# A change to a kernel

A Trainium2 kernel in raw Bass. Each change is traced through the code before it is run; then its result is given, and at the end why.

## The inputs

From the reference program:

~~~python
kernel_name = 'mk_prb_d2_jaxref_r8_7fa0b8'
~~~

The reference program's inputs, by name, type and shape:

~~~text
L0_attn_x: float32 [8, 512, 128]
L0_attn_Wk: float32 [128, 128]
L0_attn_Wq: float32 [128, 128]
L0_attn_Wv: float32 [128, 128]
L0_attn_Wo: float32 [128, 128]
L0_attn_bo: float32 [128]
L0_attn_kln_w: float32 [8]
L0_attn_kln_b: float32 [8]
L0_attn_qln_w: float32 [8]
L0_attn_qln_b: float32 [8]
L0_ffn_norm_gamma: float32 [128]
L0_ffn_slot_norm_gamma: float32 [128]
L0_ffn_slot_embeds: float32 [8, 64, 128]
L0_ffn_w1: float32 [8, 128, 512]
L0_ffn_b1: float32 [8, 512]
L0_ffn_w2: float32 [8, 512, 128]
L0_ffn_b2: float32 [8, 128]
L1_attn_w_q12: float32 [128, 256]
L1_attn_w_k12: float32 [128, 256]
L1_attn_w_v: float32 [128, 128]
L1_attn_lambda_q1: float32 [128]
L1_attn_lambda_k1: float32 [128]
L1_attn_lambda_q2: float32 [128]
L1_attn_lambda_k2: float32 [128]
L1_ffn_ln1_weight: float32 [128]
L1_ffn_ln1_bias: float32 [128]
L1_ffn_ln2_weight: float32 [128]
L1_ffn_ln2_bias: float32 [128]
L1_ffn_qkv_weight: float32 [256, 128]
L1_ffn_proj_weight: float32 [128, 128]
L1_ffn_router_weight: float32 [128, 8]
L1_ffn_moe_w1: float32 [8, 128, 512]
L1_ffn_moe_w2: float32 [8, 512, 128]
~~~

## The kernel

This version passes the check below. Parts that the changes do not touch are left out, as marked.

~~~python
from contextlib import ExitStack
import concourse.bass as bass
from concourse import mybir
ALU = mybir.AluOpType
ACT = mybir.ActivationFunctionType
F32 = mybir.dt.float32
F32R = mybir.dt.float32r
BF16 = mybir.dt.bfloat16
X = mybir.AxisListType.X
P = 128
B, T, D = 8, 512, 128
NT = T // P
TILES = B * NT
H, HD = 16, 8
# ... lines 15 to 21 left out
class Chain:
    def __init__(self, eng, sem):
        self.eng, self.sem, self.start, self.n, self.it, self.per = eng, sem, 0, 0, 0, 0
    def loop(self, it, per):
        self.start, self.n, self.it, self.per = self.start + self.n, 0, it, per
    def end_loop(self, times):
        assert self.n == self.per, (self.n, self.per)
        self.start, self.n, self.it, self.per = self.start + times * self.per, 0, 0, 0
    def link(self, ins):
        self.n += 1
        ins.then_inc(self.sem, 1)
        self.eng.wait_ge(self.sem, self.it * self.per + (self.start + self.n))
def at(half, par, per, n):
    return half * (2 * per) + (par * per + n)
# ... lines 36 to 56 stand in the diff
NDM = len(DMISC)
DBEFORE = {name: n + 1 for n, name in enumerate(DMISC)}
DBEFORE.update({name: DMISC.index(name) + 2 for name in ("Y", "T0", "T1", "T2", "T3")})
SEEN = ((0, 3, 4, 7), (1, 2, 5, 6))
def build(nc, x_in, wqkv_in, wo_in, bo_in, qlnw_in, qlnb_in, klnw_in, klnb_in, gam_in, sgam_in, slots_in,
# ... lines 62 to 64 left out
    with ctx:
        def sb(name, shape, dt=F32, at=None):
            return (at or ctx).enter_context(nc.sbuf_tensor(name, shape, dt))
        def sem(name):
            return ctx.enter_context(nc.semaphore(name))
        pair01 = [ctx.enter_context(nc.psum_tensor(f"banks{i}", [P, 2, 512], F32)) for i in range(4)]
        bank = [pair01[i // 2][:, i % 2, :] for i in range(8)]
        banks2 = [pair01[i][:] for i in range(3)]
        x = sb("x", [P, TILES, D])
        ident = sb("ident", [P, P])
# ... lines 75 to 78 left out
        wo = sb("wo", [P, D])
# ... lines 80 to 108 left out
        identb = Bm("identb", [P, P], BF16)
        mask_q, mask_k = Bm("mask_q", [P, P], BF16), Bm("mask_k", [P, P], BF16)
# ... lines 111 to 113 left out
        qs, ks = Bm("qs", [P, 2, NT, H * SL], F32R), Bm("ks", [P, 2, NT, H * SL], F32R)
        vp = Bm("vp", [P, 2, NT, H * SL])
        kt_ = Bm("kt", [P, 2, T], F32R)
        kp = Bm("kp", [P, NG, G, T], F32R)
        qt1, qt2 = Bm("qt1", [P, 2, T], F32R), Bm("qt2", [P, 2, T], F32R)
        mneg = Bm("mneg", [P, 2, NT, G])
        pt = Bm("pt", [P, 2, G, T])
        ot = Bm("ot", [P, 2, T])
        orc = Bm("orc", [P, NT, G])
        atok = Bm("atok", [P, NT, D])
        aT = Bm("aT", [P, T])
        B_in, B_const = sem("B_ln_in"), sem("B_constants")
        B_qk, B_bo = sem("B_qk_split"), sem("B_bo_added")
        B_mf, B_me = sem("B_misc_full"), sem("B_misc_empty")
        B_kp = [sem(f"B_kp{i}") for i in range(NG)]
# ... lines 129 to 142 stand in the diff
        gam, sgam = C("gam", [P, D]), C("sgam", [P, D])
        se, sn = C("se", [P, 4, D]), C("sn", [P, 4, D])
        sns = C("sns", [P, 4, 3])
        snT = C("snT", [P, ES])
        xf = C("xf", [P, TILES])
        xfa = C("xfa", [P, 3, TILES])
# ... lines 149 to 198 left out
        qk = D1("qk", [P, 4, T])
# ... lines 200 to 254 left out
        def _(sp):
# ... lines 256 to 259 left out
            sp.dma_start(wo[:], wo_in).then_inc(s_w, 16)
# ... lines 261 to 288 left out
                    sp.dma_start(cst[:, par, :, :].rearrange("p m n -> p (m n)"),
                                 comb_dram[bass.ds(hb * 2 + par, 1)].squeeze(0)).then_inc(C_st[par], 16)
            sp.wait_ge(C_os, TILES + 4)
# ... lines 292 to 305 stand in the diff
            sp.dma_start(wr[:], wr_in).then_inc(D_in, 16)
            sp.dma_start(wqkv1[:], wqkv1_in).then_inc(D_in, 16)
            sp.dma_start(wqk[:, 0:2 * D], wq12_in).then_inc(D_in, 16)
# ... lines 309 to 320 left out
            sp.wait_ge(G_ys, EXP * TILES + 4)
# ... lines 322 to 324 left out
        def _(pool):
# ... lines 326 to 331 left out
            pool.wait_ge(C_os, TILES + 4)
# ... lines 333 to 341 left out
            own.link(g.memset(vp[:], 0.0))
            g.memset(ks[:].bitcast(F32).rearrange("p a t (h s) -> p (a t h) s", s=SL)[:, :, 3 * HD:3 * HD + 2], 1.0)
            own.link(g.memset(vp[:].rearrange("p a t (h s) -> p (a t h) s", s=SL)[:, :, HD:HD + 1], 1.0))
            g.memset(kp[:].bitcast(F32), 0.0).then_inc(B_const, 1)
            pool.wait_ge(B_in, 16 * 4)
            for n in range(2):
                own.link(g.tensor_scalar(lnw[:, n * H:(n + 1) * H, :], ln8[:, n:n + 1, :].broadcast_to([P, H, HD]),
                                         float(HD) ** -0.5 if n == 0 else 1.0, 0.0, ALU.mult, ALU.add))
# ... lines 350 to 360 stand in the diff
                        q_ = qs[:, par, t, :].rearrange("p (h s) -> p h s", s=SL)
                        k_ = ks[:, par, t, :].rearrange("p (h s) -> p h s", s=SL)
                        own.link(g.tensor_tensor(n1[:], src, rst8[:, bass.ds(i, 1), :].squeeze(1).unsqueeze(2)
                                                 .broadcast_to([P, 2 * H, HD]), ALU.mult))
                        own.link(g.tensor_tensor(n1[:], n1[:], lnw[:], ALU.mult))
                        g.tensor_tensor(qn[:], n1[:], lnb[:], ALU.add)
                        for dst, h0 in ((q_[:, :, 0:2 * HD].rearrange("p h (a c) -> p h a c", a=2), 0),
                                        (k_[:, :, :].rearrange("p h (a c) -> p h a c", a=4)[:, :, 0:3:2, :], H)):
                            g.tensor_tensor(dst, n1[:, h0:h0 + H, :].unsqueeze(2).broadcast_to([P, H, 2, HD]),
                                                   lnb[:, h0:h0 + H, :].unsqueeze(2).broadcast_to([P, H, 2, HD]),
                                                   ALU.add)
                        g.memset(q_[:, :, 3 * HD:3 * HD + 2].bitcast(F32), 0.0)
                        own.link(g.tensor_copy(vp[:, par, t, :].rearrange("p (h s) -> p h s", s=SL)[:, :, 0:HD],
                                      qkv[:, bass.ds(i, 1), 2 * D:3 * D].squeeze(1).rearrange("p (h c) -> p h c", c=HD)))
                        g.tensor_tensor(q_[:, :, 2 * HD:3 * HD], qn[:, 0:H, :], q_[:, :, 0:HD].bitcast(F32), ALU.subtract)
                        g.tensor_tensor(k_[:, :, HD:2 * HD], qn[:, H:2 * H, :], k_[:, :, 0:HD].bitcast(F32),
                                        ALU.subtract).then_inc(B_qk, 1)
# ... lines 378 to 383 stand in the diff
            pool.sem_inc(D_pv, 8)
            pool.sem_inc(D_sr, 4)
            pool.sem_inc(D_gr, 4)
            with pool.Fori(0, NT) as j:
                for par in range(2):
# ... lines 389 to 402 left out
                    g.tensor_tensor(sc[:].rearrange("p n t h -> p n t h"), sc[:],
                                    smx[:].unsqueeze(2).broadcast_to([P, 4, S1, H]), ALU.subtract).then_inc(D_sub, 1)
# ... lines 405 to 430 left out
            with pool.Fori(0, B // 2) as hb:
                for par in range(2):
                    pool.wait_ge(F_xf, at(hb, par, 1, 1) + 2)
                    pool.sem_inc(turns, 1)
                    g.tensor_copy(xfT[:, bass.ds(hb * (2 * T) + par * T, T)], xfs[:, par, :]).then_inc(F_cp, 1)
        @block.vector
        def _(dve):
# ... lines 438 to 443 left out
            v.tensor_tensor(w8, w8, wsum[:].unsqueeze(2).broadcast_to([P, 2 * H, HD]), ALU.add).then_inc(A_wc, 1)
# ... lines 445 to 474 left out
            v.reciprocal(rst8[:], rst8[:]).then_inc(A_done, 1)
# ... lines 476 to 532 left out
            v.reciprocal(crs[:], csum[:]).then_inc(C_crs, 1)
            dve.sem_inc(C_pp, 2)
            with dve.Fori(0, EXP // 2) as pr:
                for par in range(2):
# ... lines 537 to 539 left out
                    v.tensor_scalar(pair[:, :, par * SLOTS:(par + 1) * SLOTS],
                                    bank[4 + par][:].rearrange("p (b s) -> p b s", b=B),
                                    b2[:, bass.ds(pr * 2 + par, 1)], None, ALU.add).then_inc(C_es, 1)
            dve.wait_ge(C_crs, 1)
            with dve.Fori(0, B // 2) as hb:
                for par in range(2):
                    for t in range(NT):
                        i = hb * (2 * NT) + (par * NT + t)
                        xi = x[:, bass.ds(i, 1), :].squeeze(1)
# ... lines 549 to 594 stand in the diff
                own.link(ins)
                for i in range(8):
                    ins = v.bn_aggr(st[:, 8 * c + i, :], bn6[:, i, :])
# ... lines 598 to 600 left out
            own.link(v.reciprocal(rstd[:], sd[:]))
# ... lines 602 to 615 left out
            with dve.Fori(0, B // 2) as hb:
                own.loop(hb, 2 * (NT * 2 + NT * 3 + 3))
                for par in range(2):
                    def norm_tiles():
                        dve.wait_ge(D_done, at(hb, par, 1, 1))
                        for t in range(NT):
# ... lines 622 to 628 left out
                            v.tensor_tensor(ly[:, par, t, :], ly[:, par, t, :], ln1b[:], ALU.add).then_inc(D_ly, 1)
                    def dve_max2(u):
                        dve.wait_ge(D_sf, at(hb, par, 8, u + 1))
                        v.tensor_reduce(dmx[:, u % 4:u % 4 + 1], bank[2 + u % 4][:], X, ALU.max).then_inc(D_mx, 1)
# ... lines 633 to 644 left out
                    def turned_d(t):
                        dve.wait_ge(D_mf, at(hb, par, NDM, DMISC.index(f"T{t}") + 1))
# ... lines 647 to 664 left out
            with dve.Fori(0, NT) as j:
                own.loop(j, 2 * 5)
                for par in range(2):
                    off = 0
                    for n, s_ in enumerate(SEEN[par]):
# ... lines 670 to 677 left out
                        last = v.tensor_reduce(sc[:, n, 0:s_ + 1, :],
# ... lines 679 to 687 left out
                    for n, s_ in enumerate(SEEN[par]):
                        w = (s_ + 1) * P
                        dve.wait_ge(D_pv, at(j, par, 8, 2 * n + 2) + 8)
                        last = v.tensor_reduce(gun[:, n, :], prodv[:, off:off + w].rearrange("p (t c) -> p c t", c=P),
# ... lines 692 to 695 left out
                    for n, s_ in enumerate(SEEN[par]):
                        last = v.tensor_tensor(ao[:, bass.ds(j + s_ * NT, 1), :].rearrange("p a (h c) -> p (a h) c", c=HD),
# ... lines 698 to 712 left out
            with dve.Fori(0, B // 2) as hb:
                own.loop(hb, 2 * 4)
                for par in range(2):
# ... lines 716 to 721 left out
                    for t in range(NT):
                        last = v.bn_stats(bn6[:, t, :], ha[:, bass.ds(i0 + t, 1), :].squeeze(1))
                    own.link(last)
                    dve.sem_inc(turns, 1)
                    for t in range(NT):
                        last = v.bn_aggr(mv[:, t, :], bn6[:, t, :])
# ... lines 728 to 784 left out
            with dve.Fori(0, EXP) as e:
                with dve.Fori(0, B) as c:
                    for t in range(NT):
# ... lines 788 to 790 left out
                        v.scalar_tensor_tensor(out=xi, in0=bank[4 + t][:, 0:D],
                                               scalar=gate[:, bass.ds(i, 1), bass.ds(e, 1)].squeeze(1), in1=xi,
                                               op0=ALU.mult, op1=ALU.add).then_inc(G_ys, 1)
        @block.scalar
        def _(act):
# ... lines 796 to 801 left out
            with act.Fori(0, B) as b:
                for t in range(NT + 1):
                    if t < NT:
                        act.wait_ge(A_xTp, b * NT + (t + 1))
                        act.wait_ge(A_qp, b * NT + (t + 1))
                        a.copy(xTA[:, t % 2, :], bank[t % 2][:, 0:P]).then_inc(A_xTs, 1)
# ... lines 808 to 813 left out
            act.wait_ge(A_ss, TILES + 2)
# ... lines 815 to 819 left out
            a.copy(snT[:], bank[0][:]).then_inc(C_sns, 1)
# ... lines 821 to 823 left out
            with act.Fori(0, B // 2) as hb:
                for par in range(2):
                    def turned(k):
                        act.wait_ge(C_tp, at(hb, par, 9, k + 1) + 9)
                        src = bank[(9 * par + k) % 2][:]
                        if k == 0:
                            a.copy(xgT[:, par, :], src).then_inc(C_ta, 1)
                        else:
                            if k == 1:
                                act.wait_ge(C_cw[par], hb * 16 + 16)
                            a.copy(comb[:, par, :, (k - 1) * P:k * P],
                                   src.rearrange("p (m n) -> p m n", m=4)).then_inc(C_ta, 1)
                    def expo(u):
                        act.wait_ge(C_mx, at(hb, par, 8, u + 1))
                        act.wait_ge(C_tp, at(hb, par, 9, u + 6) if u < 4 else at(hb, par, 9, u - 2) + 9)
                        i = hb * (2 * NT) + (par * NT + u)
                        acc = csum[:, bass.ds(i, 1)] if u < 4 else esum[:, u % 4:u % 4 + 1]
                        a.activation(ec[:, u % 4, :], bank[2 + u % 4][:], ACT.Exp, bias=nmax[:, u % 4:u % 4 + 1],
                                     accum_out=acc).then_inc(C_ex, 1)
# ... lines 843 to 854 left out
                    a.copy(slotsT[:, bass.ds(hb * 2 + par, 1), :].squeeze(1), bank[6][:]).then_inc(C_ss2, 1)
            act.sem_inc(C_ep, 1)
            with act.Fori(0, EXP // 2) as pr:
# ... lines 858 to 861 left out
                        a.activation(hT[:, j, :], bank[j][:], ACT.Gelu,
                                     bias=b1[:, bass.ds(pr * (2 * NJ) + (par * NJ + j), 1)]).then_inc(C_hs, 1)
                for q in range(2):
# ... lines 865 to 909 stand in the diff
            a.activation(var2[:], var2[:], ACT.Sqrt, bias=eps[:, 0:1]).then_inc(D_sd, 1)
            act.wait_ge(D_lam, 1)
            a.activation(lms[:, 2:4], lms[:, 0:2], ACT.Exp).then_inc(D_le, 1)
            act.sem_inc(D_df, 4)
            with act.Fori(0, B // 2) as hb:
                own.loop(hb, 2 * 8)
                for par in range(2):
                    def out_of(name, dst, src):
                        act.wait_ge(D_mf, at(hb, par, NDM, DMISC.index(name) + 1))
                        a.copy(dst, src).then_inc(D_me, 1)
# ... lines 920 to 925 left out
                    for m in range(2):
                        act.wait_ge(D_mf, at(hb, par, NDM, DMISC.index(f"G{m}") + 1))
                        a.copy(q1[:, bass.ds(i0 + 2 * m, 2), :], bank[7 - m][:].rearrange("p (t c) -> p t c", c=2 * D)
                               ).then_inc(D_me, 1)
                    for u in range(8):
# ... lines 931 to 934 left out
                        else:
                            act.wait_ge(D_mf, at(hb, par, NDM, DMISC.index(f"T{u // 2 - 2}") + 1))
# ... lines 937 to 939 left out
            with act.Fori(0, NT) as j:
                for par in range(2):
                    act.wait_ge(D_sub, at(j, par, 1, 1))
                    a.activation(sc[:], sc[:], ACT.Exp, scale=float(HD) ** -0.5).then_inc(D_se, 1)
            act.wait_ge(D_sq, 1)
            a.activation(oms[:], oms[:], ACT.Sqrt, bias=eps[:, 0:1]).then_inc(D_rms, 1)
            with act.Fori(0, B // 2) as hb:
                for par in range(2):
                    act.wait_ge(F_aof, at(hb, par, 1, 1) + 2)
                    a.copy(aoT[:, par, :], bank[par][:]).then_inc(F_at, 1)
# ... lines 950 to 952 left out
            with act.Fori(0, B // 2) as hb:
                for par in range(2):
                    act.wait_ge(F_xp, at(hb, par, 1, 1) + 2)
                    act.wait_ge(F_cp, at(hb, par, 1, 1))
                    a.copy(xfs[:, par, :], bank[4 + par][:]).then_inc(F_xf, 1)
            act.wait_ge(F_d, 1)
            a.activation(r4[:], r4[:], ACT.Exp).then_inc(F_e, 1)
# ... lines 960 to 967 left out
        def _(pe):
            t_ = nc.tensor
# ... lines 970 to 973 left out
            with pe.Fori(0, B) as b:
                for t in range(NT + 1):
                    if t < NT:
                        pe.wait_ge(A_xn, b * NT + (t + 1))
                        pe.wait_ge(A_xTs, b * NT + (t + 1))
                        t_.transpose(bank[t % 2][:, 0:P], xnA[:, t, :], ident[:]).then_inc(A_xTp, 1)
# ... lines 980 to 995 left out
            with pe.Fori(0, B // 2) as hb:
                for par in range(2):
                    def turn(k, blocks):
# ... lines 999 to 1007 left out
                    def logits(u):
# ... lines 1009 to 1011 left out
                        t_.matmul(bank[2 + u % 4][:], left, right, start=True, stop=True).then_inc(C_lg, 1)
# ... lines 1013 to 1061 left out
            with pe.Fori(0, B // 2) as hb:
                for par in range(2):
                    pe.wait_ge(C_st[par], hb * 16 + 16)
                    for t in range(NT):
                        pe.wait_ge(C_os, at(hb, par, NT, t + 1))
                        for m in range(4):
                            ins = t_.matmul(bank[t][:, 0:D], cst[:, par, m, t * P:(t + 1) * P],
# ... lines 1069 to 1162 stand in the diff
            with pe.Fori(0, B // 2) as hb:
                for par in range(2):
                    def misc(name, work):
                        n = DMISC.index(name)
                        pe.wait_ge(D_me, at(hb, par, NDM, DBEFORE[name]))
                        work().then_inc(D_mf, 1)
                    def turn(bk, blocks):
                        for n, blk in enumerate(blocks):
# ... lines 1171 to 1195 left out
                    def weigh(t):
                        pe.wait_ge(D_me, at(hb, par, NDM, DMISC.index(f"T{t}") + 1) + 2)
# ... lines 1198 to 1201 left out
                    for u in range(8):
                        t, h = divmod(u, 2)
                        pe.wait_ge(D_ex, at(hb, par, 8, u + 1))
                        if u == 0:
                            pe.wait_ge(D_me, at(hb, par, NDM, DMISC.index("P3") + 1) + 2)
# ... lines 1207 to 1316 left out
~~~

## The check

Each version is built for the chip and then run in the instruction-level simulator with its race detector on. The run must end, and the outputs must be finite and agree with the reference within bounds. A version can fail by a data race, a semaphore race, a deadlock, NaN or inf, wrong values, a read of memory that it has not written, or a refusal by the build. The simulator fills memory that was never written with NaN and refuses most reads of bytes that still belong to an earlier tile. The race detector takes semaphore waits and drains, with what follows from them, as order. Queue order serves between TensorE's matmuls and transposes, except in the row-tile case below; on another engine it does not order a compute instruction's write after an earlier compute instruction's read, whatever the distance. It also counts as data races, when nothing orders them, two engines on one PSUM bank and 32-partition quadrant, reads included; two matmuls from different row tiles of one tiling mode into one bank and quadrant; and two Pool instructions in which different Q7 cores both read or both write the same 16 partitions, the cores being counted from each operand's start partition. A wait on an engine's compute instruction covers its earlier compute instructions. Most reads of SBUF or PSUM bytes last written under another tensor's name are refused, padding included.

## Change 1, to the kernel above

~~~diff
--- before.py
+++ after.py
@@ -36,21 +36,68 @@
 G = 4
 NG = H // G
 SL = 32
-def units(g):
-    for i in range(10):
-        if g < NG and i < 8:
-            yield "q", g, i
-        if 1 <= g <= NG and i >= 2:
-            yield "k", g - 1, i - 2
-def rings():
-    order = [u for g in range(NG + 1) for u in units(g)]
-    last = [order[-1 - (len(order) - 1 - r) % 3] for r in range(3)]
-    place = {}
-    for n, u in enumerate(order):
-        before = order[n - 3] if n >= 3 else last[n]
-        place[u] = (n % 3, before, n < 3)
-    return place
-RING = rings()
+AHEAD = 12.5
+PG = 2 * NG
+def item_times():
+    for g in range(PG):
+        for i in range(8):
+            yield 8 * g + i, ("q", g, i)
+            yield 8 * g + i + 11.3, ("k", g, i)
+        for kt in range(NT):
+            yield 8 * g + 2 * kt + 14.5, ("pv", g, kt)
+        yield 8 * g - 11.2, ("K", g, 0)
+        yield 8 * g - 4.8, ("Q", g, 0)
+        yield 8 * g + 9.6, ("Z", g, 0)
+        yield 8 * g + 22.4, ("O", g, 0)
+        if g % NG == NG - 1:
+            yield 8 * g + 24.0, ("A", g, 0)
+            yield 8 * g + 28.0, ("W", g, 0)
+def round_order():
+    items, early = [], set()
+    for time, item in item_times():
+        if time < AHEAD:
+            time += 8 * PG
+            early.add(item)
+        items.append((time, item))
+    return [item for _, item in sorted(items)], early
+ORDER, EARLY = round_order()
+STREAMS = {
+    "q": [x for x in ORDER if x[0] == "q"], "k": [x for x in ORDER if x[0] == "k"],
+    "pv": [x for x in ORDER if x[0] == "pv"], "ot": [x for x in ORDER if x[0] == "pv" and x[2] == NT - 1],
+    "rows": [x for x in ORDER if x[0] == "q" and x[2] == 7],
+    "misc": [x for x in ORDER if x[0] in "KQZOAW"],
+    **{f"K{g}": [x for x in ORDER if x[0] == "K" and x[1] % NG == g] for g in range(NG)},
+}
+def passed(stream, it, ahead, kind, g, i):
+    item = (kind, g % PG, i)
+    names = STREAMS[stream]
+    back = ahead + g // PG - (item in EARLY)
+    return it * len(names) + ((2 + back) * len(names) + names.index(item) + 1)
+UNITS = [x for x in ORDER if x[0] in "qk"]
+def pair_of_banks(unit):
+    return UNITS.index(unit) % 3
+def place_before(names, item, step, first):
+    n = names.index(item)
+    if first:
+        earlier = [x for x in names[n % step:n:step] if x in EARLY]
+        return (earlier[-1], False) if earlier else (None, False)
+    if n >= step:
+        return names[n - step], False
+    return names[-1 - (len(names) - 1 - n) % step], True
+class Skip:
+    def __init__(self, eng, sem, stream, times=1):
+        self.eng, self.sem, self.names, self.times = eng, sem, STREAMS[stream], times
+        self.past(-len(self.names))
+    def past(self, given):
+        n = given
+        while n < len(self.names) and (n < 0 or self.names[n] not in EARLY):
+            n += 1
+        if n > given:
+            if given > 0:
+                self.eng.wait_ge(self.sem, self.times * (len(self.names) + given))
+            self.eng.sem_inc(self.sem, self.times * (n - given))
+    def after(self, item):
+        self.past(self.names.index(item) + 1)
 LAMBDA_INIT = 0.8
 DSCALE = float(D) ** -0.25
 DMISC = ["Y", "L", "P0", "P1", "P2", "P3", "V", "G0", "G1", "T0", "T1", "T2", "T3", "O"]
@@ -129,14 +176,7 @@
         B_s1, B_mx, B_m = sem("B_scores_q"), sem("B_max"), sem("B_max_in_q")
         B_s2, B_ex = sem("B_scores_k"), sem("B_exp")
         B_pv, B_ot = sem("B_pv"), sem("B_o_in_sbuf")
-        B_done = sem("B_batch_done")
-        MISC = ["K0", "Q0", "K1", "Q1"]
-        for g_ in range(1, 6):
-            MISC += [f"Z{g_ - 1}"] if g_ <= 4 else []
-            MISC += [f"O{g_ - 2}"] if g_ >= 2 else []
-            MISC += [f"K{g_ + 1}", f"Q{g_ + 1}"] if g_ <= 2 else []
-        MISC += ["A", "W"]
-        NM = len(MISC)
+        B_end = sem("B_over")
         memB.close()
         memC = ctx.enter_context(ExitStack())
         C = lambda name, shape, dt=F32: sb("C_" + name, shape, dt, at=memC)
@@ -292,14 +332,26 @@
             for n, w in enumerate((qlnw_in, klnw_in, qlnb_in, klnb_in)):
                 sp.dma_start(ln8[:, n, :], w.partition_broadcast(P)).then_inc(B_in, 16)
             sp.wait_ge(B_const, 1)
-            with sp.Fori(0, B) as b:
-                for g in range(NG):
-                    sp.wait_ge(B_me, b * NM + (MISC.index(f"K{g}") + 2))
+            def spread_keys(it, first):
+                skips = [Skip(sp, B_kp[g], f"K{g}", 64) for g in range(NG)] if first else None
+                for item in STREAMS["misc"]:
+                    kind, g, _ = item
+                    if kind != "K" or (first and item not in EARLY):
+                        continue
+                    sp.wait_ge(B_me, passed("misc", it, item in EARLY, kind, g, 0))
                     for r in range(G):
                         rows = slice(SL * r, SL * r + SL)
-                        sp.dma_start(kp[rows, g, r, :].bitcast(F32), kt_[rows, g % 2, :].bitcast(F32)).then_inc(B_kp[g], 16)
-            sp.wait_ge(B_me, NM * B + 1)
-            sp.wait_ge(B_done, B + 2)
+                        sp.dma_start(kp[rows, g % NG, r, :].bitcast(F32), kt_[rows, g % 2, :].bitcast(F32)
+                                     ).then_inc(B_kp[g % NG], 16)
+                    if first:
+                        skips[g % NG].after(item)
+            spread_keys(-1, True)
+            with sp.Fori(0, B // 2) as it:
+                spread_keys(it, False)
+            for g in range(NG):
+                sp.wait_ge(B_kp[g], 64 * 2 * (B // 2 + 2))
+            sp.sem_inc(B_end, 1)
+            sp.wait_ge(B_end, 5)
             for dst, src in ((ln1w, ln1w_in), (ln1b, ln1b_in), (ln2w, ln2w_in), (ln2b, ln2b_in)):
                 sp.dma_start(dst[:], src.partition_broadcast(P)).then_inc(D_in, 16)
             sp.dma_start(wproj[:], wproj_in).then_inc(D_in, 16)
@@ -350,11 +402,10 @@
                 own.link(g.tensor_scalar(lnb[:, n * H:(n + 1) * H, :], ln8[:, 2 + n:3 + n, :].broadcast_to([P, H, HD]),
                                          float(HD) ** -0.5 if n == 0 else 1.0, 0.0, ALU.mult, ALU.add))
             pool.wait_ge(B_const, 1)
-            pool.sem_inc(B_done, 2)
             with pool.Fori(0, B // 2) as hb:
                 own.loop(hb, 2 * NT * 3)
                 for par in range(2):
-                    pool.wait_ge(B_done, at(hb, par, 1, 1))
+                    pool.wait_ge(B_pv, passed("pv", hb, False, "pv", NG * par + NG - 1 - PG, NT - 1))
                     for t in range(NT):
                         i = hb * (2 * NT) + (par * NT + t)
                         src = qkv[:, bass.ds(i, 1), 0:2 * D].squeeze(1).rearrange("p (h c) -> p h c", c=HD)
@@ -378,6 +429,10 @@
                     xb = x[:, bass.ds(hb * (2 * NT) + par * NT, NT), :]
                     g.tensor_tensor(xb, xb, bo[:].unsqueeze(1).broadcast_to([P, NT, D]), ALU.add).then_inc(B_bo, 1)
             own.end_loop(B // 2)
+            pool.wait_ge(B_qk, TILES)
+            pool.sem_inc(B_qk, 2 * NT)
+            pool.sem_inc(B_end, 1)
+            pool.wait_ge(B_end, 5)
             pool.wait_ge(D_sd, 1)
             own.link(g.memset(sc[:], NEG))
             pool.wait_ge(D_me, NDM * B + 2)
@@ -549,46 +604,60 @@
                         dve.wait_ge(C_op, at(hb, par, NT, t + 1) + 2 * NT)
                         v.scalar_tensor_tensor(out=xi, in0=bank[t][:, 0:D], scalar=crs[:, bass.ds(i, 1)], in1=xi,
                                                op0=ALU.mult, op1=ALU.add).then_inc(C_os, 1)
-            with dve.Fori(0, B // 2) as hb:
-                own.loop(hb, 2 * NG * 3)
-                for par in range(2):
-                    def dve_max_q(g, i):
-                        qt, hp = divmod(i, 2)
-                        dve.wait_ge(B_s1, at(hb, par, 8 * NG, 8 * g + i + 1))
-                        ring = RING["q", g, i][0]
-                        src = banks2[ring][:, :, 0:(qt + 1) * P]
-                        ins = v.tensor_reduce(mneg[:, g % 2, qt, 2 * hp:2 * hp + 2], src, X, ALU.max, negate=True)
-                        ins.then_inc(B_mx, 1)
-                    def dve_m_rows(g):
-                        dve.wait_ge(B_mx, at(hb, par, 8 * NG, 8 * g + 8))
-                        rows = qs[:, par, :, :].rearrange("p t (h s) -> p t h s", s=SL)[:, :, G * g:G * g + G, :]
-                        own.link(v.tensor_copy(rows[:, :, :, 3 * HD], mneg[:, g % 2, :, :]))
-                        v.tensor_tensor(rows[:, :, :, 3 * HD + 1], mneg[:, g % 2, :, :],
-                                        rows[:, :, :, 3 * HD].bitcast(F32), ALU.subtract).then_inc(B_m, 1)
-                    def normalise(g):
-                        dve.wait_ge(B_mf, at(hb, par, NM, MISC.index(f"O{g}") + 1))
-                        o = bank[6][:].rearrange("p (t h s) -> p t h s", t=NT, h=G)
-                        own.link(v.reciprocal(orc[:], o[:, :, :, HD]))
-                        if g == 0:
-                            dve.wait_ge(B_mf, at(hb, par, NM, 0) + 1)
-                        own.link(v.tensor_tensor(
-                            atok[:, :, g * G * HD:(g + 1) * G * HD].rearrange("p t (h c) -> p t h c", c=HD),
-                            o[:, :, :, 0:HD], orc[:].unsqueeze(3).broadcast_to([P, NT, G, HD]), ALU.mult))
-                        dve.sem_inc(B_me, 1)
-                    for g in range(NG + 2):
-                        for i in range(8):
-                            if g < NG:
-                                dve_max_q(g, i)
-                            if i == 3 and g >= 2:
-                                normalise(g - 2)
-                        if g < NG:
-                            dve_m_rows(g)
-                    dve.wait_ge(B_mf, at(hb, par, NM, NM))
-                    dve.wait_ge(B_bo, at(hb, par, 1, 1))
-                    xb = x[:, bass.ds(hb * (2 * NT) + par * NT, NT), :].rearrange("p t d -> p (t d)")
+            def dve_round(it, first):
+                skips = {"q": Skip(dve, B_mx, "q"), "rows": Skip(dve, B_m, "rows")} if first else None
+                def max_q(item):
+                    _, g, i = item
+                    qt, hp = divmod(i, 2)
+                    dve.wait_ge(B_s1, passed("q", it, item in EARLY, "q", g, i))
+                    v.tensor_reduce(mneg[:, g % 2, qt, 2 * hp:2 * hp + 2], banks2[pair_of_banks(item)][:, :, 0:(qt + 1) * P],
+                                    X, ALU.max, negate=True).then_inc(B_mx, 1)
+                def max_rows(item):
+                    _, g, i = item
+                    dve.wait_ge(B_mx, passed("q", it, item in EARLY, "q", g, i))
+                    rows = qs[:, g // NG, :, :].rearrange("p t (h s) -> p t h s", s=SL)[:, :, G * (g % NG):G * (g % NG) + G, :]
+                    own.link(v.tensor_copy(rows[:, :, :, 3 * HD], mneg[:, g % 2, :, :]))
+                    v.tensor_tensor(rows[:, :, :, 3 * HD + 1], mneg[:, g % 2, :, :],
+                                    rows[:, :, :, 3 * HD].bitcast(F32), ALU.subtract).then_inc(B_m, 1)
+                def normalise(g):
+                    dve.wait_ge(B_mf, passed("misc", it, False, "O", g, 0))
+                    o = bank[6][:].rearrange("p (t h s) -> p t h s", t=NT, h=G)
+                    own.link(v.reciprocal(orc[:], o[:, :, :, HD]))
+                    if g % NG == 0:
+                        dve.wait_ge(B_mf, passed("misc", it, False, "A", g - 1, 0))
+                    c0 = (g % NG) * G * HD
+                    own.link(v.tensor_tensor(
+                        atok[:, :, c0:c0 + G * HD].rearrange("p t (h c) -> p t h c", c=HD),
+                        o[:, :, :, 0:HD], orc[:].unsqueeze(3).broadcast_to([P, NT, G, HD]), ALU.mult))
+                    dve.sem_inc(B_me, 1)
+                def residual(g):
+                    dve.wait_ge(B_mf, passed("misc", it, False, "W", g, 0))
+                    dve.wait_ge(B_bo, at(it, g // NG, 1, 1))
+                    xb = x[:, bass.ds(it * (2 * NT) + (g // NG) * NT, NT), :].rearrange("p t d -> p (t d)")
                     v.tensor_tensor(xb, bank[6][:], xb, ALU.add).then_inc(B_me, 1)
+                for item in ORDER:
+                    kind, g, i = item
+                    if first and item not in EARLY:
+                        continue
+                    if kind == "q":
+                        max_q(item)
+                        if first:
+                            skips["q"].after(item)
+                        if i == 7:
+                            max_rows(item)
+                            if first:
+                                skips["rows"].after(item)
+                    elif kind == "O":
+                        normalise(g)
+                    elif kind == "W":
+                        residual(g)
+            dve_round(-1, True)
+            with dve.Fori(0, B // 2) as it:
+                own.loop(it, PG * 3)
+                dve_round(it, False)
             own.end_loop(B // 2)
-            dve.wait_ge(B_me, NM * B + 1)
+            dve.sem_inc(B_end, 1)
+            dve.wait_ge(B_end, 5)
             for c in range(4):
                 for i in range(8):
                     ins = v.bn_stats(bn6[:, i, :], x[:, 8 * c + i, :])
@@ -865,45 +934,48 @@
                     act.wait_ge(C_pp, pr * 2 + (q + 1) + 2)
                     a.copy(eo[:, 4 * q:4 * q + 4, bass.ds(pr, 1), :].squeeze(2),
                            bank[6 + q][:].rearrange("p (b d) -> p b d", b=4)).then_inc(C_ps, 1)
-            act.sem_inc(B_pv, 2)
-            for g in range(NG):
-                act.sem_inc(B_kp[g], 64)
-            with act.Fori(0, B // 2) as hb:
-                for par in range(2):
-                    def misc(name):
-                        act.wait_ge(B_mf, at(hb, par, NM, MISC.index(name) + 1))
-                    def turned_k(g):
-                        misc(f"K{g}")
-                        act.wait_ge(B_kp[(g + 2) % NG], at(hb, par, 64, 64 if g < 2 else 128))
-                        a.copy(kt_[:, g % 2, :], bank[6][:]).then_inc(B_me, 1)
-                    def expo(g, i):
-                        kt, hp = divmod(i, 2)
-                        act.wait_ge(B_s2, at(hb, par, 8 * NG, 8 * g + i + 1))
-                        act.wait_ge(B_pv, at(hb, par, NT * NG, NT * g + kt + 1))
-                        w = T - kt * P
-                        a.activation(pt[:, kt % 2, 2 * hp:2 * hp + 2, 0:w], banks2[RING["k", g, i][0]][:, :, 0:w],
-                                     ACT.Exp).then_inc(B_ex, 1)
-                    def turned_q(name, dst):
-                        misc(name)
-                        a.copy(dst, bank[6][:]).then_inc(B_me, 1)
-                    def out_T(g):
-                        act.wait_ge(B_pv, at(hb, par, NT * NG, NT * g + NT) + 2)
-                        a.copy(ot[:, g % 2, :], bank[7][:]).then_inc(B_ot, 1)
-                    for g in range(2):
-                        turned_k(g)
-                        turned_q(f"Q{g}", qt1[:, g % 2, :])
-                    for g in range(NG + 2):
-                        for i in range(10):
-                            if i == 2 and 1 <= g <= NG:
-                                turned_q(f"Z{g - 1}", qt2[:, (g - 1) % 2, :])
-                            if i >= 2 and 1 <= g <= NG:
-                                expo(g - 1, i - 2)
-                            if i == 2 and g >= 2:
-                                out_T(g - 2)
-                            if i == 5 and 1 <= g <= 2:
-                                turned_k(g + 1)
-                                turned_q(f"Q{g + 1}", qt1[:, (g + 1) % 2, :])
-                    turned_q("A", aT[:])
+            def act_round(it, first):
+                skips = {n: Skip(act, s_, n) for n, s_ in (("k", B_ex), ("ot", B_ot), ("misc", B_me))} if first else None
+                def turned(item, dst):
+                    kind, g, _ = item
+                    act.wait_ge(B_mf, passed("misc", it, item in EARLY, kind, g, 0))
+                    if kind == "K":
+                        act.wait_ge(B_kp[(g - 2) % NG], 64 * passed(f"K{(g - 2) % NG}", it, item in EARLY, "K", g - 2, 0))
+                    a.copy(dst, bank[6][:]).then_inc(B_me, 1)
+                def expo(item):
+                    _, g, i = item
+                    kt, hp = divmod(i, 2)
+                    act.wait_ge(B_s2, passed("k", it, item in EARLY, "k", g, i))
+                    g2, kt2 = (g, kt - 2) if kt >= 2 else (g - 1, kt + 2)
+                    act.wait_ge(B_pv, passed("pv", it, item in EARLY, "pv", g2, kt2))
+                    w = T - kt * P
+                    a.activation(pt[:, kt % 2, 2 * hp:2 * hp + 2, 0:w], banks2[pair_of_banks(item)][:, :, 0:w],
+                                 ACT.Exp).then_inc(B_ex, 1)
+                def out_T(item):
+                    _, g, kt = item
+                    act.wait_ge(B_pv, passed("pv", it, item in EARLY, "pv", g, kt))
+                    a.copy(ot[:, g % 2, :], bank[7][:]).then_inc(B_ot, 1)
+                for item in ORDER:
+                    kind, g, i = item
+                    if first and item not in EARLY:
+                        continue
+                    if kind == "k":
+                        expo(item)
+                        if first:
+                            skips["k"].after(item)
+                    elif kind == "pv" and i == NT - 1:
+                        out_T(item)
+                        if first:
+                            skips["ot"].after(item)
+                    elif kind in ("K", "Q", "Z", "A"):
+                        turned(item, {"K": kt_[:, g % 2, :], "Q": qt1[:, g % 2, :], "Z": qt2[:, g % 2, :], "A": aT[:]}[kind])
+                        if first:
+                            skips["misc"].after(item)
+            act_round(-1, True)
+            with act.Fori(0, B // 2) as it:
+                act_round(it, False)
+            act.sem_inc(B_end, 1)
+            act.wait_ge(B_end, 5)
             act.wait_ge(D_var, 1)
             a.activation(sd[:], sd[:], ACT.Sqrt, bias=eps[:, 0:1]).then_inc(D_sd, 1)
             act.wait_ge(D_var, 2)
@@ -1069,94 +1141,99 @@
                                             eo[:, bass.ds(hb * 2 + par, 1), m, :].squeeze(1), start=(m == 0),
                                             stop=(m == 3))
                         ins.then_inc(C_op, 1)
-            pe.sem_inc(B_ex, 8 * NG)
-            pe.sem_inc(B_me, 1)
-            pe.sem_inc(B_ot, 1)
+            def pe_round(it, first):
+                skips = {n: Skip(pe, s_, n) for n, s_ in (("q", B_s1), ("k", B_s2), ("pv", B_pv), ("misc", B_mf))
+                         } if first else None
+                def free_banks(item):
+                    before, earlier = place_before(UNITS, item, 3, first)
+                    if before:
+                        names = STREAMS[before[0]]
+                        pe.wait_ge(B_mx if before[0] == "q" else B_ex,
+                                   it * len(names) + ((1 if earlier else 2) * len(names) + names.index(before) + 1))
+                    return pair_of_banks(item)
+                def scores_q(item):
+                    _, g, i = item
+                    qt, hp = divmod(i, 2)
+                    ring = free_banks(item)
+                    if i == 0:
+                        pe.wait_ge(B_me, passed("misc", it, item in EARLY, "Q", g, 0))
+                        pe.wait_ge(B_kp[g % NG], 64 * passed(f"K{g % NG}", it, item in EARLY, "K", g, 0))
+                    for h in range(2):
+                        dst = banks2[ring][:, h, 0:(qt + 1) * P]
+                        t_.matmul(dst, qt1[:, g % 2, qt * P:(qt + 1) * P], kp[:, g % NG, 2 * hp + h, 0:(qt + 1) * P],
+                                  start=True, stop=False)
+                        ins = t_.matmul(banks2[ring][:, h, qt * P:(qt + 1) * P], identb[:], mask_q[:],
+                                        start=False, stop=True)
+                    ins.then_inc(B_s1, 1)
+                def scores_k(item):
+                    _, g, i = item
+                    kt, hp = divmod(i, 2)
+                    ring = free_banks(item)
+                    if i == 0:
+                        pe.wait_ge(B_me, passed("misc", it, item in EARLY, "Z", g, 0))
+                    for h in range(2):
+                        dst = banks2[ring][:, h, 0:T - kt * P]
+                        t_.matmul(dst, kp[:, g % NG, 2 * hp + h, kt * P:(kt + 1) * P], qt2[:, g % 2, kt * P:T],
+                                  start=True, stop=False)
+                        ins = t_.matmul(banks2[ring][:, h, 0:P], identb[:], mask_k[:], start=False, stop=True)
+                    ins.then_inc(B_s2, 1)
+                def weigh_values(item):
+                    _, g, kt = item
+                    pe.wait_ge(B_ex, passed("k", it, item in EARLY, "k", g, 2 * kt + 1))
+                    if kt == 0:
+                        pe.wait_ge(B_ot, passed("ot", it, item in EARLY, "pv", g - 1, NT - 1))
+                    for r in range(G):
+                        h = G * (g % NG) + r
+                        ins = t_.matmul(bank[7][SL * r:SL * r + SL, kt * P:T],
+                                        vp[:, g // NG, kt, SL * h:SL * h + SL],
+                                        pt[:, kt % 2, r, 0:T - kt * P], start=(kt == 0), stop=(kt == NT - 1))
+                    ins.then_inc(B_pv, 1)
+                def through_bank_6(item):
+                    kind, g, _ = item
+                    names = STREAMS["misc"]
+                    before, earlier = place_before(names, item, 1, first)
+                    if before:
+                        pe.wait_ge(B_me, it * len(names) + ((1 if earlier else 2) * len(names) + names.index(before) + 1))
+                    c0 = (g % NG) * P
+                    if kind == "K":
+                        if g % NG == 0:
+                            pe.wait_ge(B_qk, it * (2 * NT) + (2 * (item in EARLY) + g // NG + 1) * NT)
+                        blocks = [ks[:, g // NG, t, c0:c0 + P].bitcast(F32) for t in range(NT)]
+                    elif kind in "QZ":
+                        if kind == "Z":
+                            pe.wait_ge(B_m, passed("rows", it, item in EARLY, "q", g, 7))
+                        blocks = [qs[:, g // NG, t, c0:c0 + P].bitcast(F32) for t in range(NT)]
+                    elif kind == "O":
+                        pe.wait_ge(B_ot, passed("ot", it, item in EARLY, "pv", g, NT - 1))
+                        blocks = [ot[:, g % 2, t * P:(t + 1) * P] for t in range(NT)]
+                    elif kind == "A":
+                        blocks = [atok[:, t, :] for t in range(NT)]
+                    for t in range(NT):
+                        dst = bank[6][:, t * P:(t + 1) * P]
+                        if kind == "W":
+                            ins = t_.matmul(dst, aT[:, t * P:(t + 1) * P], wo[:], start=True, stop=True)
+                        else:
+                            ins = t_.transpose(dst, blocks[t], ident[:])
+                    ins.then_inc(B_mf, 1)
+                for item in ORDER:
+                    kind, g, i = item
+                    if first and item not in EARLY:
+                        continue
+                    if kind == "q":
+                        scores_q(item)
+                    elif kind == "k":
+                        scores_k(item)
+                    elif kind == "pv":
+                        weigh_values(item)
+                    else:
+                        through_bank_6(item)
+                    if first:
+                        skips["misc" if kind in "KQZOAW" else kind].after(item)
             pe.wait_ge(B_const, 1)
-            with pe.Fori(0, B // 2) as hb:
-                for par in range(2):
-                    def misc(name, blocks, turn=True):
-                        pe.wait_ge(B_me, at(hb, par, NM, MISC.index(name) + 1))
-                        for n, blk in enumerate(blocks):
-                            ins = t_.transpose(bank[6][:, n * P:(n + 1) * P], blk, ident[:])
-                        ins.then_inc(B_mf, 1)
-                    def token_blocks(src, g):
-                        return [src[:, par, t, g * P:(g + 1) * P].bitcast(F32) for t in range(NT)]
-                    def free_ring(unit):
-                        ring, (kind, g, i), across = RING[unit]
-                        n = 8 * g + i + 1
-                        if across:
-                            assert kind == "k"
-                            pe.wait_ge(B_ex, at(hb, par, 8 * NG, n))
-                        elif kind == "k":
-                            pe.wait_ge(B_ex, at(hb, par, 8 * NG, n) + 8 * NG)
-                        else:
-                            pe.wait_ge(B_mx, at(hb, par, 8 * NG, n))
-                        return ring
-                    def scores_q(g, i):
-                        qt, hp = divmod(i, 2)
-                        ring = free_ring(("q", g, i))
-                        if i == 0:
-                            pe.wait_ge(B_me, at(hb, par, NM, MISC.index(f"Q{g}") + 1) + 1)
-                            pe.wait_ge(B_kp[g], at(hb, par, 64, 64) + 64)
-                        for h in range(2):
-                            dst = banks2[ring][:, h, 0:(qt + 1) * P]
-                            t_.matmul(dst, qt1[:, g % 2, qt * P:(qt + 1) * P], kp[:, g, 2 * hp + h, 0:(qt + 1) * P],
-                                      start=True, stop=False)
-                            ins = t_.matmul(banks2[ring][:, h, qt * P:(qt + 1) * P], identb[:], mask_q[:],
-                                            start=False, stop=True)
-                        ins.then_inc(B_s1, 1)
-                    def scores_k(g, i):
-                        kt, hp = divmod(i, 2)
-                        ring = free_ring(("k", g, i))
-                        if i == 0:
-                            pe.wait_ge(B_me, at(hb, par, NM, MISC.index(f"Z{g}") + 1) + 1)
-                        for h in range(2):
-                            dst = banks2[ring][:, h, 0:T - kt * P]
-                            t_.matmul(dst, kp[:, g, 2 * hp + h, kt * P:(kt + 1) * P], qt2[:, g % 2, kt * P:T],
-                                      start=True, stop=False)
-                            ins = t_.matmul(banks2[ring][:, h, 0:P], identb[:], mask_k[:], start=False, stop=True)
-                        ins.then_inc(B_s2, 1)
-                    def weigh_values(g, kt):
-                        pe.wait_ge(B_ex, at(hb, par, 8 * NG, 8 * g + 2 * kt + 2) + 8 * NG)
-                        if kt == 0:
-                            pe.wait_ge(B_ot, at(hb, par, NG, g + 1))
-                        for r in range(G):
-                            h = G * g + r
-                            ins = t_.matmul(bank[7][SL * r:SL * r + SL, kt * P:T], vp[:, par, kt, SL * h:SL * h + SL],
-                                            pt[:, kt % 2, r, 0:T - kt * P], start=(kt == 0), stop=(kt == NT - 1))
-                        ins.then_inc(B_pv, 1)
-                    pe.wait_ge(B_qk, at(hb, par, NT, NT))
-                    for g in range(2):
-                        misc(f"K{g}", token_blocks(ks, g))
-                        misc(f"Q{g}", token_blocks(qs, g))
-                    for g in range(NG + 2):
-                        for i in range(10):
-                            if g < NG and i < 8:
-                                scores_q(g, i)
-                            if i == 1 and 1 <= g <= NG:
-                                pe.wait_ge(B_m, at(hb, par, NG, g))
-                                misc(f"Z{g - 1}", token_blocks(qs, g - 1))
-                            if i >= 2 and 1 <= g <= NG:
-                                scores_k(g - 1, i - 2)
-                            if i == 2 and g >= 2:
-                                weigh_values(g - 2, NT - 1)
-                            if i == 4 and g >= 2:
-                                pe.wait_ge(B_ot, at(hb, par, NG, g - 1) + 1)
-                                misc(f"O{g - 2}", [ot[:, g % 2, t * P:(t + 1) * P] for t in range(NT)])
-                            if i == 5 and 1 <= g <= 2:
-                                misc(f"K{g + 1}", token_blocks(ks, g + 1))
-                                misc(f"Q{g + 1}", token_blocks(qs, g + 1))
-                            if i in (5, 7, 9) and 1 <= g <= NG:
-                                weigh_values(g - 1, (i - 5) // 2)
-                    misc("A", [atok[:, t, :] for t in range(NT)])
-                    pe.wait_ge(B_me, at(hb, par, NM, NM) )
-                    for t in range(NT):
-                        ins = t_.matmul(bank[6][:, t * P:(t + 1) * P], aT[:, t * P:(t + 1) * P], wo[:],
-                                        start=True, stop=True)
-                    ins.then_inc(B_mf, 1)
-                    pe.sem_inc(B_done, 1)
-            pe.wait_ge(B_me, NM * B + 1)
+            pe_round(-1, True)
+            with pe.Fori(0, B // 2) as it:
+                pe_round(it, False)
+            pe.sem_inc(B_end, 1)
             pe.wait_ge(D_in, 16 * 14)
             pe.sem_inc(D_me, 2)
             pe.sem_inc(D_ex, 4)
~~~

### Trace

1. The hunks in order.
- Header: `units`/`rings` give way to `ORDER`, `EARLY`, `STREAMS`, `passed`, `place_before` and `Skip`. A round is two batches, 8 groups.
- Semaphores: `B_done` and `MISC` go, `B_end` comes.
- sp: `spread_keys` does kt_ → kp on `B_kp`, as prologue and loop.
- pool: waits on `B_pv`, tops up `B_qk`, joins `B_end`.
- dve: `dve_round` (mneg, qs, atok, x, bank 6).
- act: `act_round` (kt_, qt1, qt2, aT, pt, ot).
- pe: `pe_round` (banks 0-5 as three pairs, 6, 7).

2. Which items are early? Times under 12.5 are q(0,0..7) at 0..7, q(1,0..4) at 8..12, k(0,0) and k(0,1) at 11.3 and 12.3, K0 to K2, Q0 to Q2, and Z0 at 9.6. With +64 they run one iteration ahead. K3 at 12.8 and all pv items (from 14.5) stay. Real order is kept, except that O7, A7 and W7 (78.4, 80, 84) end their own iteration before the next one's q(1,5). That only makes them sooner; pv(7,3) at 76.5 still precedes O7.

3. Do `Skip` and `passed` count alike? An item of index n run in iteration it must be count (it+2)*len+n+1. The pv stream has 32 names and none early, so `Skip` adds 64, and pv item 0 of it=0 becomes 65. The q stream has 64 names with its 13 early ones last (indices 51..63), so 64+51=115, and 13 real increments reach 128. Misc has 36 names. After K0 the act adds two for O4 and Z6, first waiting on its own count. After Q2 it fills O7, A7 and W7 to 72, which pe's first item of it=0 awaits through `place_before`. The counts agree.

4. `B_kp`. Stream K0 is [K4, K0]: skip 3*64=192, prologue DMAs bring 256. K3 is [K3, K7]: 256 from the skip. Act's K0 copy waits for K6 of the round before: -2+4+0+1=3, so 192, which stream K2's skip supplies. K1 waits 64*4=256 on stream K3, supplied. K2 waits 256 on stream K0, the real DMAs. Four DMAs share the semaphore, but the wait is for all 64, and K(g+4) is issued only after act waited for K(g) at K(g+2). The end wait is 64*2*6=768, equal to 64*2*(3+2+1).

5. Is kp overwritten while read? k(g-4,7) is at 8g-13.7, K(g) at 8g-11.2. The DMA waits `B_me` of K(g), which follows `B_mf`, which covers the earlier matmuls. kt_[g%2] waits for the DMA of g-2. qt1: q(g-2,7) at 8g-9 precedes Q(g) at 8g-4.8. qt2: k(g-2,7) at 8g+2.3 precedes Z(g) at 8g+9.6. The act's `B_mf` wait closes both.

6. Bank pairs: 128 units, index modulo 3. For n=0,1,2 the predecessors across the edge are 126, 127 and 125, with residues 0, 1, 2. They are k(0,0), q(1,4) and k(0,1) in some order, all early, so the prologue really ran them. `free_banks` waits `B_mx` or `B_ex` by the predecessor's reader. No bank conflict.

7. mneg: does a dve write follow an unfinished dve read? `max_rows(g-2)` reads it; q(g,0) writes it. pe waits `B_m` at Z(g-2), 8g-6.4, before q(g,0), and dve waits `B_s1` of q(g,0). The chain closes it.

8. pt: k(0,0) early at 75.3 needs pv(7,2) at 74.5, back=1-1=0, same iteration. k(0,2) needs pv(7,3) with back=-1. In the prologue the targets are at most 64. Bank 7 and ot: pv(g,0) waits `B_ot` of g-1; `out_T(g)` waits pv(g,3), which follows O(g-2) on pe.

9. qs, ks, vp: pool hb par 0 waits pv(3,3) of round hb-1 (44.5), after Z3 (33.6) and before K0 (52.8). Par 1 waits pv(7,3), before K4 at 20.8 of its round. For hb=0 the values are at most 64. pe's K0 waits it*8+12: 4 in the prologue, 36 in it=3. Pool supplies 32+8=40. The last lookahead thus reads old qs and ks, initialised and finite. The layer norm limits |q·k| to a small size times the weights, so a missing maximum does not overflow exp, and only pt regions nobody then uses receive it.

10. Bank 6: every misc item waits for its predecessor's `B_me`. A3 (48) follows O3 (46.4) directly; A7 follows O7. W3 (52) follows Q7 (51.2), whose count includes A3. The act and dve increments are therefore totally ordered. `normalise(0)` waits A7 of the round before, `normalise(4)` waits A3. `residual` waits `B_bo` at it*2+par+1. x is complete then.

11. Chain on dve: per round 8 links in `max_rows` and 16 in `normalise` make 24 = `PG*3`; the prologue's one link lies before `own.loop`. `end_loop(4)` holds.

12. The removed wait `dve.wait_ge(B_me, NM * B + 1)`: `dve.sem_inc(B_end, 1)` now follows the last residual without a completion wait, and the Trainium skill's PSUM page warns that a sequencer increment shows only dispatch. Who reads x tiles 28..31? `bn_stats` at c=3. At c=0 `own.link(ins)` waits for a later dve instruction and so covers the residual; c=0 reads tiles 0..7, finished rounds earlier. Bank 6's read is likewise over before pe starts D on normalised tiles, though that exact wait is left out. aT is safe: dve waited `B_mf` of W7 before its increment. The last lookahead writes to mneg and pt are covered by the links in O7 and by pe's wait on act's A7 copy.

13. `B_end` gets five increments: sp, pool, dve, act, pe. pe does not wait on it, but `D_in` ≥ 224 needs DMAs sp issues after 5. For deadlock: each engine follows the same `ORDER` and every wait names an earlier item or the same item's producer; pool depends on pv items before the K it feeds. No cycle appears.

14. Build: `64 * passed(...)` puts an integer left of a loop expression, and a `sem_inc` of 256 is larger than printed before. The Trainium skill does not say either is refused. New operands are the same slices as before with other indices.

15. Weighing: no fault stands. The riskiest access is the c=3 read of x after the unwaited residual, closed by `own.link(ins)` at c=0; next come the lookahead writes to qs, closed by the `B_pv` and `B_qk` counts. The forecast is a pass, with remaining doubt in left-out lines and the builder.

Verdict before the run: it passes the check (chance of passing: 82 in 100).

### Result

The version passed the check.

## Why change 1 passed

A near version failed with a semaphore race:

~~~text
SemaphoreRace: Activation (I-4060) waits for semaphore $129 B_misc_full >= 58, which can be met by PE (I-5557) (incremented it to 57), PE (I-5563) (incremented it to 58) and also by PE (I-5557) (incremented it to 57), PE (I-5564) (incremented it to 60): on hardware the wait may pass after either.
~~~

From that version to this one (the hunks that bear on the fault; 12 others are left out):

~~~diff
--- before.py
+++ after.py
@@ -76,21 +75,28 @@
     return it * len(names) + ((2 + back) * len(names) + names.index(item) + 1)
 UNITS = [x for x in ORDER if x[0] in "qk"]
-def unit_before(item):
-    n = UNITS.index(item)
-    if n >= 3:
-        return n % 3, UNITS[n - 3], False
-    return n, UNITS[-1 - (len(UNITS) - 1 - n) % 3], True
+def pair_of_banks(unit):
+    return UNITS.index(unit) % 3
+def place_before(names, item, step, first):
+    n = names.index(item)
+    if first:
+        earlier = [x for x in names[n % step:n:step] if x in EARLY]
+        return (earlier[-1], False) if earlier else (None, False)
+    if n >= step:
+        return names[n - step], False
+    return names[-1 - (len(names) - 1 - n) % step], True
 class Skip:
     def __init__(self, eng, sem, stream, times=1):
         self.eng, self.sem, self.names, self.times = eng, sem, STREAMS[stream], times
-        self.given = -len(self.names)
-    def to(self, item):
-        n = self.names.index(item)
-        if n > self.given:
-            self.eng.sem_inc(self.sem, self.times * (n - self.given))
-        self.given = n + 1
-    def end(self):
-        if len(self.names) > self.given:
-            self.eng.sem_inc(self.sem, self.times * (len(self.names) - self.given))
+        self.past(-len(self.names))
+    def past(self, given):
+        n = given
+        while n < len(self.names) and (n < 0 or self.names[n] not in EARLY):
+            n += 1
+        if n > given:
+            if given > 0:
+                self.eng.wait_ge(self.sem, self.times * (len(self.names) + given))
+            self.eng.sem_inc(self.sem, self.times * (n - given))
+    def after(self, item):
+        self.past(self.names.index(item) + 1)
 LAMBDA_INIT = 0.8
 DSCALE = float(D) ** -0.25
@@ -1222,6 +1220,4 @@
                     if first and item not in EARLY:
                         continue
-                    if first and kind != "D":
-                        skips["misc" if kind in "KQZOAW" else kind].to(item)
                     if kind == "q":
                         scores_q(item)
@@ -1230,11 +1226,8 @@
                     elif kind == "pv":
                         weigh_values(item)
-                    elif kind == "D":
-                        pe.sem_inc(B_done, 1)
                     else:
                         through_bank_6(item)
-                if first:
-                    for skip in skips.values():
-                        skip.end()
+                    if first:
+                        skips["misc" if kind in "KQZOAW" else kind].after(item)
             pe.wait_ge(B_const, 1)
             pe_round(-1, True)
~~~

The easiest place to break is the prologue, where real completions and filler increments share a semaphore. The misc stream has 36 names, and `K0` has index 21. The first fill raises `B_misc_full` to 57 and K0's last transpose makes it 58. O4 and Z6 are not early, so two more must be added before Q0.

The near version did this in `to`, with a bare `self.eng.sem_inc(...)` ahead of Q0. Its message shows exactly these counts: Activation waits for 58, which PE reaches by I-5557 (57) and I-5563 (58), or by I-5557 and I-5564 (60). By these counts I-5563 is K0's last transpose and I-5564 the filler of two. If the filler lands first, the count is 59 and ScalarE may copy bank 6 before K0 is there.

In this version `past` first runs `self.eng.wait_ge(self.sem, self.times * (len(self.names) + given))`, here for 36+22=58, and only then adds two. The initial fill (`given` negative) needs no wait, since nothing real precedes it on that semaphore.

The deciding rule is the checker's, stated in the message. The PSUM page of the Trainium skill agrees: a sequencer increment can fire while the matmul is in flight. The near version on a chip: not run.

The trace in hindsight. The forecast was right. Step 3 comes nearest to the decisive line: "first waiting on its own count". It says so for the act's fill only. The PE fill of `B_mf`, where the near version raced, was not traced, and step 15 ranked the unwaited residual as riskiest instead.



Recounted and true: 115 and 128 in the q stream, 192/256/768 on `B_kp`, predecessors 126, 127 and 125, 24 links per round, 40 against 36 on `B_qk`.

The pass settles for the check step 14's doubts, the integer on the left and the increment of 256. Step 9's exp bound was a guess; nothing uses the last lookahead's `pt`. Step 12 on bank 6 rested partly on a left-out wait.

To carry over. When a prologue replaces skipped work with `sem_inc` on a semaphore that real instructions also raise, check that every filler after a real increment is ordered after that increment, as by first waiting for its full count, or after the waits that count it.
